# A change to a kernel

A Trainium2 kernel in raw Bass. Each change is traced through the code before it is run; then its result is given, and at the end why.

## The inputs

The reference program's inputs, by name, type and shape:

~~~text
L0_attn_x: float32 [2, 4096, 256]
L0_attn_Wq: float32 [256, 256]
L0_attn_Wk: float32 [256, 256]
L0_attn_Wv: float32 [256, 256]
L0_attn_Walpha: float32 [256, 16]
L0_attn_Wbeta: float32 [256, 16]
L0_attn_A_log: float32 [16]
L0_attn_dt_bias: float32 [16]
L0_attn_Wgate: float32 [256, 256]
L0_attn_Wout: float32 [256, 256]
L0_attn_rms_w: float32 [16]
L0_ffn_gate_w: float32 [32, 256]
L0_ffn_gate_b: float32 [32]
L0_ffn_w1: float32 [32, 257, 1024]
L0_ffn_w2: float32 [32, 1025, 256]
L0_c: float32 [2, 256]
L0_wmod: float32 [256, 1536]
L1_attn_q_w: float32 [256, 256]
L1_attn_q_b: float32 [256]
L1_attn_k_w: float32 [256, 256]
L1_attn_k_b: float32 [256]
L1_attn_v_w: float32 [256, 256]
L1_attn_v_b: float32 [256]
L1_attn_pk_w: float32 [256, 256]
L1_attn_pk_b: float32 [256]
L1_attn_pv_w: float32 [256, 256]
L1_attn_pv_b: float32 [256]
L1_ffn_gate_w: float32 [12, 256]
L1_ffn_expert_bias: float32 [12]
L1_ffn_w1: float32 [8, 512, 256]
L1_ffn_w2: float32 [8, 256, 512]
L1_c: float32 [2, 256]
L1_wmod: float32 [256, 1536]
~~~

## The kernel

This version passes the check below. Parts that the changes do not touch are left out, as marked.

~~~python
import concourse.bass as bass
from concourse import mybir
from concourse.alu_op_type import AluOpType as ALU
from contextlib import ExitStack
F32 = mybir.dt.float32
ACT = mybir.ActivationFunctionType
AX = mybir.AxisListType
AP = bass.AP
BATCH, SEQ, DIM = 2, 4096, 256
TOKENS = BATCH * SEQ
P = 128
HALVES = DIM // P
HEADS, HEAD = 16, 16
CHUNK = 16
# ... lines 15 to 17 left out
MODS = 6 * DIM
MOD_SA, MOD_CA, MOD_GA, MOD_SB, MOD_CB, MOD_GB = range(6)
START = 1
def at(signals):
    return signals + START
# ... lines 23 to 41 left out
class Chain:
    def __init__(self, engine, sem, start=0):
        self.engine, self.sem, self.start, self.steps = engine, sem, start, 0
        self.last = (sem, start)
    def wait(self):
        self.engine.wait_ge(self.last[0], at(self.last[1]))
    def done(self, instruction):
        self.steps += 1
        self.last = (self.sem, self.start + self.steps)
        return instruction.then_inc(self.sem, 1)
    def tell(self, instruction, sem, value):
        self.last = (sem, value)
        return instruction.then_inc(sem, 1)
def spread(ap, size):
    return ap.unsqueeze(len(ap.shape)).broadcast_to(list(ap.shape) + [size])
# ... lines 57 to 62 left out
def build_modulation(nc, d):
    with ExitStack() as ctx:
        sb = lambda name, shape: ctx.enter_context(nc.sbuf_tensor(name, shape, F32))
        sem = Semaphores(nc, ctx, "")
# ... lines 67 to 69 left out
        rows = sb("mod_rows", [BATCH, 2, MODS])
        tmp = sb("mod_tmp", [BATCH, 2, 2, DIM])
        out_ps = ctx.enter_context(nc.psum_tensor("mod_ps", [BATCH, 2, 4 * 512], F32))
# ... lines 73 to 75 left out
        with nc.Block() as block:
            @block.sync
            def _(sync):
# ... lines 79 to 82 left out
                for l in range(2):
                    for b in range(BATCH):
                        for g in range(GROUPS_PER_BATCH):
                            sync.dma_start(d["mod"][l, b * GROUPS_PER_BATCH + g:b * GROUPS_PER_BATCH + g + 1, :],
                                           rows[b:b + 1, l, :]).then_inc(stored, 16)
                all_steps = d["mod_steps"].shape[0]
                for step in range(all_steps):
                    b = step * BATCH // all_steps
                    sync.dma_start(d["mod_steps"][step:step + 1, :], rows[b:b + 1, 1, :]).then_inc(stored, 16)
                sync.wait_ge(stored, at(16 * (2 * GROUPS + all_steps)))
            @block.scalar
            def _(act):
# ... lines 95 to 97 left out
                for l in range(2):
                    ins = act.copy(rows[:, l, :], out_ps[:, l, 0:MODS])
                    ins.then_inc(copied, 1)
# ... lines 101 to 110 left out
            def _(vec):
# ... lines 112 to 117 left out
                for m in (MOD_GA, MOD_GB):
# ... lines 119 to 125 left out
                    ins = vec.tensor_tensor(part[:, :, m, :], tmp[:, 0], tmp[:, 1], ALU.mult)
                    if m == MOD_GB:
                        seq.tell(ins, gated, 1)
                    else:
                        seq.done(ins)
def layernorm_moments(vec, seq, x, stats, moments, scale_shift, tiles, variances_ready, variances_value):
# ... lines 132 to 145 left out
    seq.tell(vec.scalar_tensor_tensor(var, total, 1.0 / DIM, gap, ALU.mult, ALU.add), variances_ready, variances_value)
def layernorm_scale(vec, seq, x, moments, scale_shift, tiles, rooted, rooted_value, out=None):
# ... lines 148 to 151 left out
    for j in range(tiles):
        seq.done(vec.tensor_scalar(out[:, j, :], x[:, j, :], moments[:, 0, j:j + 1], scale_shift[:, 0, j:j + 1],
                                   ALU.subtract, ALU.mult))
def layernorm_steps(vec, seq, x, stats, moments, scale_shift, tiles, rooted, rooted_value, variances_ready, variances_value, out=None):
    layernorm_moments(vec, seq, x, stats, moments, scale_shift, tiles, variances_ready, variances_value)
    layernorm_scale(vec, seq, x, moments, scale_shift, tiles, rooted, rooted_value, out)
PROJ = 4 * DIM + 2 * HEADS
AB = 2 * HEADS
TILE_CHUNKS = P // CHUNK
TILES_OF_GROUP = CHUNK
TILES = TOKENS // P
PAIRS = CHUNK * CHUNK * HEADS
UNITS, WIDTH = 4, 64
QUAD = P // UNITS
def unit_column(u):
    return (u % HALVES) * P + (u // HALVES) * WIDTH
def unit_rows(dram, u, chunk, count):
    return dram[u, :, bass.ds(chunk, count), :].rearrange("t c f -> c t f")
def tile_rows(dram, tile):
    return dram[tile * P:(tile + 1) * P, :]
def build_delta_chunks(nc, d, gamma_last):
    T = CHUNK
    LN = 4
    LAST_A = TILES + 3
    B_AT, C_LAG = TILES_OF_GROUP + 4, TILES_OF_GROUP + 20
    GAMMA_AT = 6
    ITERATIONS = TILES + C_LAG + 1
    PAIR_ROW = 2 * PAIRS // T
    V, K, Q = 0, DIM, 2 * DIM
    with ExitStack() as ctx:
        sb = lambda name, shape: ctx.enter_context(nc.sbuf_tensor("dc_" + name, shape, F32))
        ps = lambda name, shape: ctx.enter_context(nc.psum_tensor("dc_" + name, shape, F32))
        sem = Semaphores(nc, ctx, "dc_")
        both = range(2)
        weights = sb("weights", [P, HALVES, PROJ])
        ident = sb("ident", [P, P])
# ... lines 188 to 194 left out
        scale = sb("scale", [P, 2, LN])
        hT = [sb(f"hT{i}", [P, HALVES, P]) for i in both]
        rows = [sb(f"rows{i}", [P, 4 * DIM]) for i in range(3)]
# ... lines 198 to 212 left out
        Z, AZ, EZ, SQ, W2, ACC, DT, ALPHA, BETA, GAMMA = range(10)
        last = sb("last", [P, HEADS, HEAD])
# ... lines 215 to 217 left out
        blocks = [sb(f"blocks{i}", [P, HEADS, 2, T]) for i in both]
# ... lines 219 to 225 left out
        consts, cleared, rate_ready = map(sem, ("consts", "cleared", "rate_ready"))
        x_in = [sem(f"x_in{i}") for i in both]
        order, order_b, var_ready, rooted, h_ready, turned, hT_ready = map(sem, ("order", "order_b", "var_ready", "rooted", "h_ready", "turned", "hT_ready"))
        vk_done, vk_copied, ab_done, ab_copied, qg_done, rows_ready = map(sem, ("vk_done", "vk_copied", "ab_done", "ab_copied", "qg_done", "rows_ready"))
        squared, small_ready, t2_done, qkT_ready, paired, half_ready, selected = map(sem, (
# ... lines 231 to 234 left out
        b_in, b_small_in, norms_rooted, beta_ready, z_ready, z_abs, z_exp, dt_ready, alpha_ready = map(sem, (
            "b_in", "b_small_in", "norms_rooted", "beta_ready", "z_ready", "z_abs", "z_exp", "dt_ready", "alpha_ready"))
        last_ready, last_turned, last_copied, fac_ready, solved, qkd_ready = map(sem, (
            "last_ready", "last_turned", "last_copied", "fac_ready", "solved", "qkd_ready"))
        fac_out, inverse_out, qkd_out = map(sem.from_zero, ("fac_out", "inverse_out", "qkd_out"))
        c_in = [sem(f"c_in{i}") for i in range(3)]
        blocks_ready, sides_ready, scaled, tile_solved, vw_copied = map(sem, ("blocks_ready", "sides_ready", "scaled", "tile_solved", "vw_copied"))
        out_done = [sem.from_zero(f"out_done{i}") for i in both]
        CONSTS = 16 * (5 + 4 * BATCH)
# ... lines 244 to 247 left out
        with nc.Block() as block:
            @block.sync
            def _(sync):
                def load_x(q):
                    if q >= 2:
                        sync.wait_ge(turned, at((q - 1) * LN))
# ... lines 254 to 267 left out
                def load_tile(c):
# ... lines 269 to 277 left out
                    sync.dma_start(c_rows[i][:, :], tile_rows(d["rows"], c)[:, 0:3 * DIM]).then_inc(c_in[i], 16)
                load_x(0)
                sync.dma_start(weights[:, :, :], d["w_proj"].rearrange("(k p) n -> p k n", p=P)).then_inc(consts, 16)
                sync.dma_start(ident[:, :], d["ident"]).then_inc(consts, 16)
# ... lines 282 to 301 left out
            def _(pool):
                def store_tile(n):
                    pool.wait_ge(rows_ready, at(n + 1))
                    pool.dma_start(tile_rows(d["rows"], n), rows[n % 3][:, :]).then_inc(rows_out[n % 3], 16)
# ... lines 306 to 313 left out
                for n in range(ITERATIONS):
# ... lines 315 to 322 left out
                    if m == TILES_OF_GROUP - 2:
                        pool.wait_ge(solved, at(g + 1))
# ... lines 325 to 337 left out
            def _(pe):
                pe.wait_ge(consts, at(CONSTS))
                def turn(n):
# ... lines 341 to 348 left out
                    mm.then_inc(turned, 1)
# ... lines 350 to 385 left out
                def turn_last(g, solves):
                    pe.wait_ge(last_ready, at(g + 1))
# ... lines 388 to 427 left out
            def _(act):
                act.wait_ge(consts, at(CONSTS))
                act.activation(rate[:, 1, :], rate[:, 0, :], ACT.Exp).then_inc(rate_ready, 1)
                def root(q):
                    act.wait_ge(var_ready, at(q + 1))
                    act.activation(scale[:, 1, :], scale[:, 0, :], ACT.Sqrt).then_inc(rooted, 1)
                def copy_turned(n):
                    act.wait_ge(turned, at(n + 1))
# ... lines 436 to 439 left out
                    for k in range(HALVES):
                        ins = act.activation(hT[n % 2][:, k, :], t1_ps[:, k * P:(k + 1) * P], ACT.Identity, bias=mod_T[:, b, 0, k:k + 1], scale=mod_T[:, b, 1, k:k + 1])
                    ins.then_inc(hT_ready, 1)
                def copy_vk(n):
# ... lines 444 to 448 left out
                    act.copy(rows[n % 3][:, 0:2 * DIM], rows_ps[:, :]).then_inc(vk_copied, 1)
                def copy_ab(n):
# ... lines 451 to 453 left out
                    act.copy(small_row[n % 2][:, 0:AB], t1_ps[:, 2 * P:2 * P + AB]).then_inc(ab_copied, 1)
                def copy_qkT(n):
# ... lines 456 to 459 left out
                    for par in range(2):
                        ins = act.activation(kz[n % 2][:, par, :, :].rearrange("p k t -> p (k t)"), t2_ps[:, 2 * P:4 * P], ACT.Copy, scale=parity[:, par:par + 1])
                    ins.then_inc(qkT_ready, 1)
                def copy_qg(n):
                    act.wait_ge(qg_done, at(n + 1))
                    act.copy(rows[n % 3][:, 2 * DIM:4 * DIM], rows_ps[:, :]).then_inc(rows_ready, 1)
                def square(n):
# ... lines 467 to 469 left out
                    act.activation(squares[n % 2][:, :], rows[n % 3][:, K:K + 2 * DIM], ACT.Square).then_inc(squared, 1)
                def take_first_half(m):
# ... lines 472 to 474 left out
                    act.activation(first_half[:, :].rearrange("p (n t) -> p n t", t=T), pair_ps[:, :, :].rearrange("p r (n c t) -> p (r n) c t", c=2, t=T)[:, :, 0, :],
                                   ACT.Copy, scale=parity[:, 0:1]).then_inc(half_ready, 1)
                def row(n):
                    return steps[:, n, :]
                def make_blocks(c):
# ... lines 480 to 482 left out
                    for par in range(2):
                        ins = act.activation(blocks[c % 2][:, :, par, :], inverse[c % 3][:, :, :], ACT.Copy, scale=parity[:, par:par + 1])
                    ins.then_inc(blocks_ready, 1)
                def copy_vw(c):
# ... lines 487 to 489 left out
                    act.copy(out[c % 2][:, 0:2 * DIM], solve_ps[:, :]).then_inc(vw_copied, 1)
                root(0)
                copy_turned(0)
                for n in range(ITERATIONS):
# ... lines 494 to 513 left out
                    if m == 1:
# ... lines 515 to 517 left out
                        act.activation(row(EZ), row(AZ), ACT.Exp, scale=-1.0).then_inc(z_exp, 1)
                    if m == 3:
                        act.wait_ge(dt_ready, at(g + 1))
                        act.activation(row(ALPHA), row(DT), ACT.Exp, scale=-1.0).then_inc(alpha_ready, 1)
                    if m == GAMMA_AT:
                        act.wait_ge(last_turned, at(g + 1))
                        act.copy(gamma_last[:, :, g * P:(g + 1) * P], solve_ps[:, 0:2 * P].rearrange("p (k c) -> p k c", k=HALVES)).then_inc(last_copied, 1)
# ... lines 525 to 529 left out
            def _(vec):
                vec.memset(decay[:, :], 0.0).then_inc(cleared, 1)
                vec.wait_ge(cleared, at(1))
                vec.memset(view(decay[:, :], [DIM + 1, T], [T, HEADS]), 1.0).then_inc(cleared, 1)
                vec.wait_ge(cleared, at(2))
                vec.wait_ge(consts, at(CONSTS))
# ... lines 536 to 546 left out
                def sum_squares(n):
# ... lines 548 to 550 left out
                    vec.tensor_reduce(small_row[n % 2][:, AB:2 * AB], squares[n % 2][:, :].rearrange("p (h e) -> p h e", e=HEAD), AX.X, ALU.add).then_inc(small_ready, 1)
                def select(m):
# ... lines 553 to 555 left out
                    for r in range(4):
# ... lines 557 to 559 left out
                        ins = vec.scalar_tensor_tensor(to, second, parity[:, 1:2], first, ALU.mult, ALU.add)
                    ins.then_inc(selected, 1)
                def heads(ap):
# ... lines 563 to 573 left out
                def sm(n):
                    return steps[:, n, :].rearrange("p (t h) -> p t h", t=T)
# ... lines 576 to 585 left out
                def invert_norms(g):
# ... lines 587 to 591 left out
                    seq_b.done(vec.tensor_scalar(roots[:, :, HEADS:AB], roots[:, :, HEADS:AB], HEAD ** -0.5, None, ALU.mult))
                def soft_plus(g):
                    vec.wait_ge(z_exp, at(g + 1))
                    seq_b.wait()
                    seq_b.done(vec.tensor_scalar(sm(SQ), sm(EZ), 2.0, None, ALU.add))
                    seq_b.wait()
                    seq_b.done(vec.reciprocal(sm(SQ), sm(SQ)))
                    seq_b.wait()
                    seq_b.done(vec.tensor_tensor(sm(SQ), sm(EZ), sm(SQ), ALU.mult))
                    seq_b.wait()
                    seq_b.done(vec.tensor_tensor(sm(W2), sm(SQ), sm(SQ), ALU.mult))
                    seq_b.wait()
                    seq_b.done(vec.tensor_scalar(sm(ACC), sm(W2), 1.0 / 15.0, None, ALU.mult))
                    for n in (13, 11, 9, 7, 5, 3):
                        seq_b.wait()
                        seq_b.done(vec.scalar_tensor_tensor(sm(ACC), sm(ACC), 1.0 / n, sm(W2), ALU.add, ALU.mult))
                    seq_b.wait()
                    seq_b.done(vec.scalar_tensor_tensor(sm(ACC), sm(ACC), 1.0, sm(SQ), ALU.add, ALU.mult))
                    seq_b.wait()
                    seq_b.done(vec.tensor_scalar(sm(Z), sm(Z), 0.0, None, ALU.max))
                    seq_b.wait()
                    seq_b.done(vec.scalar_tensor_tensor(sm(DT), sm(ACC), 2.0, sm(Z), ALU.mult, ALU.add))
                    seq_b.wait()
                    seq_b.tell(vec.tensor_tensor(sm(DT), sm(DT), rate[:, 1:2, :].broadcast_to([P, T, HEADS]), ALU.mult), dt_ready, g + 1)
                def decays(g):
                    vec.wait_ge(alpha_ready, at(g + 1))
                    if g > 0:
                        seq_b.wait()
                        seq_b.done(vec.memset(view(decay[:, :], [DIM + 1, T], [T, HEADS]), 1.0))
                    for lag in range(1, T):
                        seq_b.wait()
                        seq_b.done(vec.tensor_tensor(lag_v(decay, lag), view(decay[:, :], [DIM + 1, T - lag], [T, HEADS], offset=lag - 1),
                                                     sm(ALPHA)[:, lag:T, :], ALU.mult))
                    seq_b.wait()
                    seq_b.done(vec.tensor_tensor(sm(GAMMA), view(decay[:, :], [1, T], [T, HEADS]),
                                                 sm(ALPHA)[:, 0:1, :].broadcast_to([P, T, HEADS]), ALU.mult))
                    seq_b.wait()
                    if g > 0:
                        vec.wait_ge(last_turned, at(g))
                    seq_b.tell(vec.tensor_copy(last[:, :, :], spread(sm(GAMMA)[:, T - 1, :], HEAD)), last_ready, g + 1)
                def factors(g):
                    r_k, r_q = roots[:, :, 0:HEADS], roots[:, :, HEADS:AB]
                    f = [fac[:, :, n * HEADS:(n + 1) * HEADS] for n in range(4)]
                    vec.wait_ge(beta_ready, at(g + 1))
                    if g > 0:
                        vec.wait_ge(fac_out, 16 * g)
                    seq_b.wait()
                    seq_b.done(vec.tensor_tensor(rows_of_pairs(decay), rows_of_pairs(decay), spread(r_k, T), ALU.mult))
                    seq_b.done(vec.tensor_tensor(sm(SQ), sm(BETA), r_k, ALU.mult))
                    seq_b.done(vec.tensor_copy(f[0], sm(BETA)))
                    seq_b.done(vec.scalar_tensor_tensor(f[3], sm(GAMMA), -1.0, r_q, ALU.mult, ALU.mult))
                    seq_b.done(vec.tensor_copy(turned_view(1), r_q))
                    seq_b.wait()
                    seq_b.done(vec.tensor_scalar(turned_view(0), sm(SQ), -1.0, None, ALU.mult))
                    seq_b.done(vec.tensor_tensor(f[1], sm(SQ), sm(GAMMA), ALU.mult))
# ... lines 647 to 657 left out
                def eliminate(g, r):
# ... lines 659 to 665 left out
                    ins = vec.tensor_tensor(rest, rest, product, ALU.add)
                    if r == T - 2:
                        seq_b.tell(ins, solved, g + 1)
                    else:
                        seq_b.done(ins)
                def weigh_queries(g, step):
# ... lines 672 to 674 left out
                    else:
                        seq_b.wait()
                        seq_b.tell(vec.tensor_tensor(rows_of_pairs(qkd), rows_of_pairs(qkd), over_rows(1), ALU.mult), qkd_ready, g + 1)
# ... lines 678 to 701 left out
                        select((n - 4) // 2)
                    if 0 <= n - 1 < TILES:
                        sum_squares(n - 1)
                    if n % LN == 2 and n // LN + 1 < TILES // LN:
                        normalize(n // LN + 1)
                    c = n - C_LAG
                    if 0 <= c < TILES:
                        scale_tile(c)
                    g, m = group_at(n)
                    if m is not None:
                        work_on_group(g, m)
                vec.wait_ge(scaled, at(TILES))
# ... lines 714 to 733 stand in the diff
        consts, cleared = map(sem, ("consts", "cleared"))
# ... lines 735 to 741 stand in the diff
        state_ready = [sem(f"state_ready{b}") for b in range(BATCH)]
        primed = sem("primed")
        decay_ready = [sem(f"decay_ready{b}") for b in range(BATCH)]
        vw_v = d["vw"].rearrange("(b i p) f -> b i p f", b=BATCH, p=P)
        vw_c = d["vw"].rearrange("(b i c t) f -> b i t c f", b=BATCH, c=N, t=CHUNK)
        PAIR = BATCH_TILES // 2
        WQ_LOADS = 2 * BATCH * 16
        LOADS = 2 * UNITS * BATCH * 16
# ... lines 750 to 767 stand in the diff
                        sync.dma_start(wq_rows[i][:, b, 1, :], vw_v[b, bass.ds(tile, 1), :, 3 * DIM:4 * DIM].rearrange("a p f -> (a p) f")).then_inc(wq_in[i], 16)
                def load(tile, i):
                    for b in range(BATCH):
                        for u in range(UNITS):
                            sync.dma_start(k_rows[i][rows_of(u), b, :, :],
                                           vw_c[b, bass.ds(tile, 1), :, :, 2 * DIM + unit_column(u):2 * DIM + unit_column(u) + WIDTH].rearrange("a t c f -> (a t) c f")).then_inc(rows_in[i], 16)
                            sync.dma_start(u_rows[i][rows_of(u), b, :, :],
                                           vw_c[b, bass.ds(tile, 1), :, :, unit_column(u):unit_column(u) + WIDTH].rearrange("a t c f -> (a t) c f")).then_inc(rows_in[i], 16)
                def store(tile, i):
                    for b in range(BATCH):
                        sync.dma_start(uqs_v[:, bass.ds(tile * N + b * (CHUNKS // BATCH), N), :], solved[i][:, b, :, :]).then_inc(out_done[i], 16)
                def tile_pair(ii, left):
                    for i in both:
                        tile = ii * 2 + i
                        for b in range(BATCH):
                            sync.wait_ge(state_written[b], at((tile + 1) * N))
                        if left > 3 + i:
                            load_wq(tile + 3, 1 - i)
                        if left > 2 + i:
                            load(tile + 2, i)
                        store(tile, i)
                for i in both:
                    load_wq(i, i)
                    load(i, i)
                sync.wait_ge(turned, at(SETS))
                load_wq(2, 0)
                with sync.Fori(0, PAIR - 2) as ii:
                    tile_pair(ii, 6)
                tile_pair(PAIR - 2, 4)
                tile_pair(PAIR - 1, 2)
                for i in both:
# ... lines 799 to 842 stand in the diff
                        turn(0, 0, 0, n, k)
                with pe.Fori(0, PAIR - 1) as ii:
                    tile_pair(ii, more=True)
                tile_pair(PAIR - 1, more=False)
            @block.scalar
# ... lines 848 to 855 stand in the diff
                        act.wait_ge(gammas_ready, at((tile + 1) * BATCH))
                        for c in range(N):
# ... lines 858 to 868 stand in the diff
                with act.Fori(0, PAIR - 1) as ii:
                    tile_pair(ii, more=True)
                tile_pair(PAIR - 1, more=False)
            @block.vector
# ... lines 873 to 890 stand in the diff
                        vec.wait_ge(rows_in[i], at((ii + 1) * LOADS))
                        vec.wait_ge(out_done[i], at(ii * STORES))
                        for c in range(N):
                            for b in range(BATCH):
                                vec.wait_ge(state_read[b], at(tile * N + c + 1))
                                vec.tensor_tensor(solved[i][:, b, c, :], u_rows[i][:, b, c, :], read_ps[b][:, 0:WIDTH], ALU.subtract).then_inc(u_ready[b], 1)
                            if c == TAKE_AT and (more or i == 0):
# ... lines 898 to 905 stand in the diff
                for n in range(SETS):
                    copy_turned(0, 0, n)
                with vec.Fori(0, PAIR - 1) as ii:
                    tile_pair(ii, more=True)
                tile_pair(PAIR - 1, more=False)
BATCH_TILES = SEQ // P
def flat(tile):
    return tile.rearrange("p t f -> p (t f)")
def build_delta_outputs(nc, d):
    T = CHUNK
    LATE = T // 2
    VEC_STEPS = 13
    FIRST_LOADS = 16 * (1 + 2 * UNITS)
    with ExitStack() as ctx:
        sb = lambda name, shape: ctx.enter_context(nc.sbuf_tensor("do_" + name, shape, F32))
        ps = lambda name, shape: ctx.enter_context(nc.psum_tensor("do_" + name, shape, F32))
        sem = Semaphores(nc, ctx, "do_")
        ident = sb("ident", [P, P])
        w_out = sb("w_out", [P, HALVES, DIM])
        rms_w = sb("rms_w", [P, HEAD])
        both = range(2)
# ... lines 927 to 939 left out
        consts, order, gate_silu, gate_scaled, rms_ready, rms_rooted, o_ready = map(sem, (
            "consts", "order", "gate_silu", "gate_scaled", "rms_ready", "rms_rooted", "o_ready"))
        turned, oT_ready, projected, y_used, x_ready = map(sem, ("turned", "oT_ready", "projected", "y_used", "x_ready"))
# ... lines 943 to 945 left out
        with nc.Block() as block:
            @block.sync
            def _(sync):
                sync.dma_start(ident[:, :], d["ident"]).then_inc(consts, 16)
                sync.dma_start(w_out[:, :, :], d["w_out"].rearrange("(k p) n -> p k n", p=P)).then_inc(consts, 16)
                sync.dma_start(rms_w[:, :], d["rms_w"].partition_broadcast(P)).then_inc(consts, 16)
                def load(g):
                    i = g % 2
                    sync.dma_start(qkd[i][:, :], chunk_rows(d["qkd"], g)).then_inc(first_in[i], 16)
                    for a, tile in enumerate((u, o)):
                        for n in range(UNITS):
                            sync.dma_start(tile[i][:, :, unit_column(n):unit_column(n) + WIDTH], unit_rows(d["uqs"][:, a], n, g * P, P)).then_inc(first_in[i], 16)
                    sync.dma_start(gate[i][:, :, :], d["rows"].rearrange("(g p t) f -> g p t f", g=GROUPS, p=P)[g, :, :, 3 * DIM:4 * DIM]).then_inc(rows_in[i], 16)
# ... lines 959 to 972 left out
            def _(act):
                with act.Fori(0, GROUPS // 2) as r:
                    for parity in both:
# ... lines 976 to 980 left out
                        for j in range(T):
                            act.wait_ge(turned, at(g * T + j + 1))
                            act.wait_ge(projected, at(g * T + j - 1 if j >= 2 else g * T))
                            act.copy(flat(oT[j % 2][:, :, :]), tr_ps[j % 2][:, 0:2 * P]).then_inc(oT_ready, 1)
            @block.gpsimd
            def _(pool):
                pool.wait_ge(consts, at(48))
                with pool.Fori(0, GROUPS // 2) as r:
                    for parity in both:
                        g = r * 2 + parity
                        pool.wait_ge(gate_silu, at(g + 1))
                        rows = gate[parity][:, :, :].rearrange("p t (h e) -> p (t h) e", e=HEAD)
                        pool.tensor_tensor(rows, rows, rms_w[:, :].unsqueeze(1).broadcast_to([P, T * HEADS, HEAD]), ALU.mult).then_inc(gate_scaled, 1)
            @block.tensor
            def _(pe):
                pe.wait_ge(consts, at(48))
                with pe.Fori(0, GROUPS // 2) as r:
                    for parity in both:
# ... lines 999 to 1010 left out
                        for j in range(T + 1):
                            if j < T:
# ... lines 1013 to 1015 left out
                                mm.then_inc(turned, 1)
# ... lines 1017 to 1067 left out
EXPERTS, TOP, HIDDEN = 32, 8, 1024
HC = HIDDEN // P
def build_token_choice(nc, d, merged, chosen):
    T = CHUNK
# ... lines 1072 to 1075 left out
    with ExitStack() as ctx:
        sb = lambda name, shape: ctx.enter_context(nc.sbuf_tensor("tc_" + name, shape, F32))
        ps = lambda name, shape: ctx.enter_context(nc.psum_tensor("tc_" + name, shape, F32))
        sem = Semaphores(nc, ctx, "tc_")
        both = range(2)
        ident = sb("ident", [P, P])
# ... lines 1082 to 1106 left out
        consts, order, shifted, weights_ready, var_ready, rooted, h_ready, turned, hT_ready = map(sem, (
            "consts", "order", "shifted", "weights_ready", "var_ready", "rooted", "h_ready", "turned", "hT_ready"))
        routed, logits_out, peak_ready, exp_done, chosen_ready, chosen_turned, chosen_copied, part_done, part_ready, summed, merged_out = map(sem, (
            "routed", "logits_out", "peak_ready", "exp_done", "chosen_ready", "chosen_turned", "chosen_copied", "part_done", "part_ready", "summed", "merged_out"))
        x_in = [sem(f"x_in{i}") for i in both]
        CONSTS = 16 * (4 + BATCH + 4 * BATCH)
        sem.start()
        with nc.Block() as block:
            @block.sync
            def _(sync):
# ... lines 1117 to 1121 left out
                sync.dma_start(ident[:, :], d["ident"]).then_inc(consts, 16)
# ... lines 1123 to 1134 left out
            def _(pe):
                pe.wait_ge(consts, at(CONSTS))
# ... lines 1137 to 1140 left out
                def turn(q, half):
# ... lines 1142 to 1148 left out
                    mm.then_inc(turned, 1)
# ... lines 1150 to 1192 left out
            def _(act):
                act.wait_ge(consts, at(CONSTS))
# ... lines 1195 to 1197 left out
                def copy_turned(q):
                    for half in range(2):
                        n = q * 2 + half
                        act.wait_ge(turned, at(n + 1))
                        if q >= 2:
                            act.wait_ge(routed, at(q - 1))
                        act.copy(hT[q % 2][:, :, half * 2 * P:(half + 1) * 2 * P], tr_ps[n % 2][:, :].rearrange("p (k t) -> p k t", k=HALVES)).then_inc(hT_ready, 1)
# ... lines 1205 to 1225 left out
                for n in range(GROUPS):
# ... lines 1227 to 1230 left out
                    act.copy(chosen_T[:, i * T:(i + 1) * T, :].rearrange("p t e -> p (t e)"), ch_ps[n % 2][:, :]).then_inc(chosen_copied, 1)
            @block.vector
            def _(vec):
                vec.wait_ge(consts, at(CONSTS))
# ... lines 1235 to 1242 left out
                def normalize(g):
# ... lines 1244 to 1249 left out
                    for j in range(T):
                        ins = vec.tensor_scalar(h[:, g, j, :], x[g % 2][:, j, :], moments[:, 0, j:j + 1], ss[:, 0, j:j + 1], ALU.subtract, ALU.mult)
# ... lines 1252 to 1292 left out
def build_experts(nc, d, merged, expert_out):
# ... lines 1294 to 1297 left out
    with ExitStack() as ctx:
        sb = lambda name, shape: ctx.enter_context(nc.sbuf_tensor("ex_" + name, shape, F32))
        ps = lambda name, shape: ctx.enter_context(nc.psum_tensor("ex_" + name, shape, F32))
        sem = Semaphores(nc, ctx, "ex_")
        both = range(2)
# ... lines 1303 to 1308 left out
        rows = sb("rows", [P, HIDDEN])
# ... lines 1310 to 1315 left out
        consts, cleared, picked_ready, up_done, rows_ready, rows_turned, h_ready, gelu_ready, down_done, outs_ready, outs_turned, finished = map(sem, (
# ... lines 1317 to 1410 left out
    T = CHUNK
    with ExitStack() as ctx:
        sb = lambda name, shape: ctx.enter_context(nc.sbuf_tensor("sc_" + name, shape, F32))
        ps = lambda name, shape: ctx.enter_context(nc.psum_tensor("sc_" + name, shape, F32))
        sem = Semaphores(nc, ctx, "sc_")
# ... lines 1416 to 1478 left out
STEP = NT * P
STEPS = SEQ // STEP
ALL_STEPS = BATCH * STEPS
# ... lines 1482 to 1488 left out
ZERO_TILES = 4
# ... lines 1490 to 1505 left out
def build_window_attention(nc, d, logits):
# ... lines 1507 to 1510 left out
    with ExitStack() as ctx:
        sb = lambda name, shape, dt=F32: ctx.enter_context(nc.sbuf_tensor("wa_" + name, shape, dt))
        ps = lambda name, shape: ctx.enter_context(nc.psum_tensor("wa_" + name, shape, F32))
        sem = Semaphores(nc, ctx, "wa_")
        ident = sb("ident", [P, P])
# ... lines 1516 to 1524 left out
        both = range(2)
# ... lines 1526 to 1561 left out
        consts, cleared, order, var_ready, rooted, h_ready = map(sem, ("consts", "cleared", "order", "var_ready", "rooted", "h_ready"))
        h_in, x_in, x_out = ([sem(f"{n}{i}") for i in both] for n in ("h_in", "x_in", "x_out"))
        turned, hT_ready, wide_done, wide_out, carried, v_done, v_used, o_done, o_used = map(sem, (
# ... lines 1565 to 1568 left out
        CONSTS = 16 * 15
# ... lines 1570 to 1573 left out
        with nc.Block() as block:
            @block.sync
            def _(sync):
                for tile, name in ((ident, "ident"), (ones, "ones"), (means, "means"), (nears, "nears"), (col_bias, "col_bias"),
                                   (band, "band"), (keep, "keep")):
# ... lines 1579 to 1617 left out
            def _(pe):
                pe.wait_ge(consts, at(CONSTS))
                pe.wait_ge(cleared, at(CLEARED))
                def turn(it, i):
# ... lines 1622 to 1719 left out
            def _(act):
# ... lines 1721 to 1740 left out
                def copy_wide(it, i, n):
                    act.wait_ge(wide_done, at(it * WIDE + n + 1))
                    m = n % 2
                    if n < 2:
                        ins = act.copy(phT[:, m, 1:1 + STEP], wide_ps[m][:, :])
                    else:
                        which = (n - 2) // 2
                        to = (qT[i][:, m, :], kT[i][:, m, WINDOW:WINDOW + STEP], pT[i][:, m, :])[which]
                        ins = act.activation(to, wide_ps[m][:, :], ACT.Identity, bias=col_bias[:, which, m:m + 1])
# ... lines 1750 to 1778 left out
                for n in range(SLOT_TILES // ZERO_TILES):
                    rows = d["xs"][n * ZERO_TILES * P:(n + 1) * ZERO_TILES * P, :]
# ... lines 1781 to 1807 left out
            def _(vec):
# ... lines 1809 to 1922 left out
                last = ALL_STEPS - 1
# ... lines 1924 to 1934 left out
        sb = lambda name, shape, dt=F32: ctx.enter_context(nc.sbuf_tensor("sl_" + name, shape, dt))
        ps = lambda name, shape: ctx.enter_context(nc.psum_tensor("sl_" + name, shape, F32))
        sem = Semaphores(nc, ctx, "sl_")
        before = sb("before", [P, P])
# ... lines 1939 to 1962 left out
        consts, order, either_ready, counted, gap_ready, gap_exp, found = map(sem, (
            "consts", "order", "either_ready", "counted", "gap_ready", "gap_exp", "found"))
# ... lines 1965 to 2071 left out
        sb = lambda name, shape, dt=F32: ctx.enter_context(nc.sbuf_tensor("dp_" + name, shape, dt))
        sem = Semaphores(nc, ctx, "dp_")
# ... lines 2074 to 2117 left out
def build_slot_experts(nc, d, route):
    tile_expert = route["tile_expert"]
    AHEAD = 2
    with ExitStack() as ctx:
        sb = lambda name, shape, dt=F32: ctx.enter_context(nc.sbuf_tensor("se_" + name, shape, dt))
        ps = lambda name, shape: ctx.enter_context(nc.psum_tensor("se_" + name, shape, F32))
        sem = Semaphores(nc, ctx, "se_")
        both = range(2)
        ident = sb("ident", [P, P])
# ... lines 2127 to 2135 left out
        consts = sem("consts")
# ... lines 2137 to 2253 left out
def build_combine(nc, d, route):
    slots, shares, pass_w = route["slots"], route["shares"], route["pass_w"]
    VEC_STEPS, PREPARE_STEPS = 30, 2
    with ExitStack() as ctx:
        sb = lambda name, shape, dt=F32: ctx.enter_context(nc.sbuf_tensor("cb_" + name, shape, dt))
        sem = Semaphores(nc, ctx, "cb_")
        both = range(2)
# ... lines 2261 to 2266 left out
        cleared, order, to_ready, passed = map(sem, ("cleared", "order", "to_ready", "passed"))
# ... lines 2268 to 2339 left out
        sb = lambda name, shape, dt=F32: ctx.enter_context(nc.sbuf_tensor("mx_" + name, shape, dt))
# ... lines 2341 to 2365 left out
def constants():
# ... lines 2367 to 2375 left out
    tables = {
        "ident": np.eye(P),
        "block_mask": np.tile(np.kron(np.eye(WIDTH // HEAD), np.ones((HEAD, HEAD))), (P // WIDTH, 1)),
# ... lines 2379 to 2437 left out
~~~

## The check

Each version is built for the chip and then run in the instruction-level simulator with its race detector on. The run must end, and the outputs must be finite and agree with the reference within bounds. A version can fail by a data race, a semaphore race, a deadlock, NaN or inf, wrong values, a read of memory that it has not written, or a refusal by the build. The simulator fills memory that was never written with NaN and refuses most reads of bytes that still belong to an earlier tile.

## Change 1, to the kernel above

~~~diff
--- before.py
+++ after.py
@@ -714,20 +714,22 @@
 BATCH_TILES = SEQ // P
 def build_state_scan(nc, d, gamma_last):
     N = TILE_CHUNKS
+    BLOCK = 2 * HEAD
+    SIDES = WIDTH // BLOCK
     with ExitStack() as ctx:
         sb = lambda name, shape: ctx.enter_context(nc.sbuf_tensor("ss_" + name, shape, F32))
         ps = lambda name, shape: ctx.enter_context(nc.psum_tensor("ss_" + name, shape, F32))
         sem = Semaphores(nc, ctx, "ss_")
         both = range(2)
         ident = sb("ident", [P, P])
-        block_mask = sb("block_mask", [P, WIDTH])
+        block_mask = sb("block_mask", [P, BLOCK])
         wq_rows = [sb(f"wq_rows{i}", [P, BATCH, 2, DIM]) for i in both]
         k_rows = [sb(f"k_rows{i}", [P, BATCH, N, WIDTH]) for i in both]
         u_rows = [sb(f"u_rows{i}", [P, BATCH, N, WIDTH]) for i in both]
         solved = [sb(f"solved{i}", [P, BATCH, N, WIDTH]) for i in both]
-        wq = [sb(f"wq{i}", [P, BATCH, UNITS, N, 2 * CHUNK]) for i in both]
+        wq = [sb(f"wq{i}", [P, BATCH, HALVES, N, 2 * CHUNK]) for i in both]
         gammas = [sb(f"gammas{i}", [P, BATCH, HALVES, N]) for i in both]
-        state = [sb(f"state{b}", [P, HALVES, WIDTH]) for b in range(BATCH)]
+        state = [sb(f"state{b}", [P, HALVES, BLOCK]) for b in range(BATCH)]
         turn_ps = [ps(f"turn_ps{i}", [P, HALVES, 2 * P]) for i in both]
         read_ps = [ps(f"read_ps{b}", [P, 512]) for b in range(BATCH)]
         write_ps = [ps(f"write_ps{b}", [P, HALVES, 512]) for b in range(BATCH)]
@@ -735,7 +737,7 @@
         rows_in = [sem(f"rows_in{i}") for i in both]
         wq_in = [sem(f"wq_in{i}") for i in both]
         out_done = [sem(f"out_done{i}") for i in both]
-        turned, wq_low, wq_high, gammas_ready = map(sem, ("turned", "wq_low", "wq_high", "gammas_ready"))
+        turned, wq_first, wq_second, gammas_ready = map(sem, ("turned", "wq_first", "wq_second", "gammas_ready"))
         state_read = [sem(f"state_read{b}") for b in range(BATCH)]
         u_ready = [sem(f"u_ready{b}") for b in range(BATCH)]
         state_written = [sem(f"state_written{b}") for b in range(BATCH)]
@@ -750,18 +752,27 @@
         STORES = BATCH * 16
         uqs_v = d["uqs"].rearrange("u a t c f -> (u a t) c f")
         SETS = BATCH * 2
+        CONSTS = (1 + P // BLOCK) * 16
         TURN_AT, COPY_AT, TAKE_AT = 1, 2, 7
         def rows_of(u):
             return slice(u * QUAD, u * QUAD + CHUNK)
-        def side_of(u):
-            return slice(u // HALVES * WIDTH, (u // HALVES + 1) * WIDTH)
+        def state_of(u, s):
+            g = u // HALVES * SIDES + s
+            return slice(g * BLOCK, (g + 1) * BLOCK)
+        def columns_of(s):
+            return slice(s * BLOCK, (s + 1) * BLOCK)
+        def blocks():
+            for turn in range(SIDES):
+                for u in range(UNITS):
+                    yield u, (u + turn) % SIDES, u % HALVES
         sem.start()
         with nc.Block() as block:
             @block.sync
             def _(sync):
                 sync.dma_start(ident[:, :], d["ident"]).then_inc(consts, 16)
-                sync.dma_start(block_mask[:, :], d["block_mask"]).then_inc(consts, 16)
-                sync.wait_ge(cleared, at(4))
+                for g in range(P // BLOCK):
+                    sync.dma_start(block_mask[g * BLOCK:(g + 1) * BLOCK, :], d["block_mask"][g * BLOCK:(g + 1) * BLOCK, columns_of(g % SIDES)]).then_inc(consts, 16)
+                sync.wait_ge(cleared, at(2))
                 def load_wq(tile, i):
                     for b in range(BATCH):
                         sync.dma_start(wq_rows[i][:, b, 0, :], vw_v[b, bass.ds(tile, 1), :, DIM:2 * DIM].rearrange("a p f -> (a p) f")).then_inc(wq_in[i], 16)
@@ -799,44 +810,46 @@
                     sync.wait_ge(out_done[i], at(PAIR * STORES))
             @block.tensor
             def _(pe):
-                pe.wait_ge(consts, at(32))
+                pe.wait_ge(consts, at(CONSTS))
                 def turn(tile, i, pair, n, k):
                     if n == 0 and k == 0:
                         pe.wait_ge(wq_in[i], at((pair + 1) * WQ_LOADS))
                     if n >= 2 and k == 0:
-                        pe.wait_ge(wq_low, at(tile * SETS + n - 1))
-                        pe.wait_ge(wq_high, at(tile * SETS + n - 1))
+                        pe.wait_ge(wq_first, at(tile * SETS + n - 1))
+                        pe.wait_ge(wq_second, at(tile * SETS + n - 1))
                     mm = pe.transpose(turn_ps[n % 2][:, k, 0:P], wq_rows[i][:, n // 2, n % 2, k * P:(k + 1) * P], ident[:, :])
                     if k == HALVES - 1:
                         mm.then_inc(turned, 1)
                 def tile_pair(ii, more):
                     for i in both:
                         tile = ii * 2 + i
-                        pe.wait_ge(wq_low, at((tile + 1) * SETS))
-                        pe.wait_ge(wq_high, at((tile + 1) * SETS))
+                        pe.wait_ge(wq_first, at((tile + 1) * SETS))
+                        pe.wait_ge(wq_second, at((tile + 1) * SETS))
                         for c in range(N):
+                            now = at(tile * N + c + 1)
+                            pe.wait_ge(state_ready[0], now)
                             turning = TURN_AT <= c < TURN_AT + SETS and (more or i == 0)
                             for b in range(BATCH):
-                                pe.wait_ge(state_ready[b], at(tile * N + c + 1))
-                                for u in range(UNITS):
-                                    k = u % HALVES
-                                    mm = pe.matmul(read_ps[b][u * QUAD:(u + 1) * QUAD, 0:WIDTH], wq[i][:, b, u, c, :], state[b][:, k, :], start=True, stop=True, skip_group_check=True)
+                                pe.wait_ge(consts, at(CONSTS))
+                                pe.wait_ge(state_ready[b], now)
+                                for u, s, k in blocks():
+                                    mm = pe.matmul(read_ps[b][u * QUAD:(u + 1) * QUAD, columns_of(s)], wq[i][state_of(u, s), b, k, c, :], state[b][state_of(u, s), k, :], start=True, stop=True, skip_group_check=True)
                                 mm.then_inc(state_read[b], 1)
                             if turning:
                                 turn(tile + 1, 1 - i, ii + i, c - TURN_AT, 0)
                             for b in range(BATCH):
-                                pe.wait_ge(decay_ready[b], at(tile * N + c + 1))
-                                pe.wait_ge(u_ready[b], at(tile * N + c + 1))
-                                for u in range(UNITS):
-                                    k = u % HALVES
-                                    mm = pe.matmul(write_ps[b][side_of(u), k, 0:WIDTH], k_rows[i][rows_of(u), b, c, :], solved[i][rows_of(u), b, c, :], start=False, stop=True, skip_group_check=True)
+                                pe.wait_ge(consts, at(CONSTS))
+                                pe.wait_ge(decay_ready[b], now)
+                                pe.wait_ge(u_ready[b], now)
+                                for u, s, k in blocks():
+                                    mm = pe.matmul(write_ps[b][state_of(u, s), k, 0:BLOCK], k_rows[i][rows_of(u), b, c, columns_of(s)], solved[i][rows_of(u), b, c, columns_of(s)], start=False, stop=True, skip_group_check=True)
                                 mm.then_inc(state_written[b], 1)
                             if turning:
                                 turn(tile + 1, 1 - i, ii + i, c - TURN_AT, 1)
                 for b in range(BATCH):
                     pe.wait_ge(state_ready[b], at(1))
                     for k in range(HALVES):
-                        mm = pe.matmul(write_ps[b][:, k, 0:WIDTH], ident[:, :], state[b][:, k, :], start=True, stop=True, skip_group_check=True)
+                        mm = pe.matmul(write_ps[b][:, k, 0:BLOCK], ident[:, :], state[b][:, k, :], start=True, stop=True, skip_group_check=True)
                 mm.then_inc(primed, 1)
                 for n in range(SETS):
                     for k in range(HALVES):
@@ -848,8 +861,8 @@
             def _(act):
                 def copy_turned(tile, i, n):
                     act.wait_ge(turned, at(tile * SETS + n + 1))
-                    act.copy(wq[i][side_of(0), n // 2, 0:HALVES, :, n % 2 * CHUNK:(n % 2 + 1) * CHUNK],
-                             turn_ps[n % 2][side_of(0), :, 0:P].rearrange("p k (c t) -> p k c t", c=N)).then_inc(wq_low, 1)
+                    act.copy(wq[i][:, n // 2, 0, :, n % 2 * CHUNK:(n % 2 + 1) * CHUNK],
+                             turn_ps[n % 2][:, 0, 0:P].rearrange("p (c t) -> p c t", c=N)).then_inc(wq_first, 1)
                 def tile_pair(ii, more):
                     for i in both:
                         tile = ii * 2 + i
@@ -858,11 +871,10 @@
                             for b in range(BATCH):
                                 act.wait_ge(state_ready[b], at(tile * N + c + 1))
                                 for k in range(HALVES):
-                                    ins = act.activation(write_ps[b][:, k, 0:WIDTH], state[b][:, k, :], ACT.Copy, scale=gammas[i][:, b, k, c:c + 1])
+                                    ins = act.activation(write_ps[b][:, k, 0:BLOCK], state[b][:, k, :], ACT.Copy, scale=gammas[i][:, b, k, c:c + 1])
                                 ins.then_inc(decay_ready[b], 1)
                             if COPY_AT <= c < COPY_AT + SETS and (more or i == 0):
                                 copy_turned(tile + 1, 1 - i, c - COPY_AT)
-                act.wait_ge(cleared, at(4))
                 for n in range(SETS):
                     copy_turned(0, 0, n)
                 act.wait_ge(primed, at(1))
@@ -873,18 +885,17 @@
             def _(vec):
                 for i in both:
                     vec.memset(u_rows[i][:, :, :, :], 0.0).then_inc(cleared, 1)
-                    vec.memset(wq[i][:, :, :, :, :], 0.0).then_inc(cleared, 1)
                 for b in range(BATCH):
                     vec.memset(state[b][:, :, :], 0.0).then_inc(state_ready[b], 1)
-                vec.wait_ge(consts, at(32))
+                vec.wait_ge(consts, at(CONSTS))
                 def take_gammas(tile, i, used):
                     for b in range(BATCH):
                         vec.wait_ge(decay_ready[b], at(used * N))
                         vec.tensor_copy(gammas[i][:, b, :, :], gamma_last[:, :, bass.ds(tile * N + b * (CHUNKS // BATCH), N)]).then_inc(gammas_ready, 1)
                 def copy_turned(tile, i, n):
                     vec.wait_ge(turned, at(tile * SETS + n + 1))
-                    vec.tensor_copy(wq[i][side_of(HALVES), n // 2, HALVES:UNITS, :, n % 2 * CHUNK:(n % 2 + 1) * CHUNK],
-                                    turn_ps[n % 2][side_of(HALVES), :, 0:P].rearrange("p k (c t) -> p k c t", c=N)).then_inc(wq_high, 1)
+                    vec.tensor_copy(wq[i][:, n // 2, 1, :, n % 2 * CHUNK:(n % 2 + 1) * CHUNK],
+                                    turn_ps[n % 2][:, 1, 0:P].rearrange("p (c t) -> p c t", c=N)).then_inc(wq_second, 1)
                 def tile_pair(ii, more):
                     for i in both:
                         tile = ii * 2 + i
@@ -898,8 +909,8 @@
                                 take_gammas(tile + 1, 1 - i, tile)
                             for b in range(BATCH):
                                 vec.wait_ge(state_written[b], at(tile * N + c + 1))
-                                vec.tensor_tensor(state[b][:, :, :], write_ps[b][:, :, 0:WIDTH],
-                                                  block_mask[:, :].unsqueeze(1).broadcast_to([P, HALVES, WIDTH]), ALU.mult).then_inc(state_ready[b], 1)
+                                vec.tensor_tensor(state[b][:, :, :], write_ps[b][:, :, 0:BLOCK],
+                                                  block_mask[:, :].unsqueeze(1).broadcast_to([P, HALVES, BLOCK]), ALU.mult).then_inc(state_ready[b], 1)
                             if COPY_AT <= c < COPY_AT + SETS and (more or i == 0):
                                 copy_turned(tile + 1, 1 - i, c - COPY_AT)
                 take_gammas(0, 0, 0)
~~~

### Trace

1. The hunks, all inside `build_state_scan`.
- Adds `BLOCK = 32`, `SIDES = 2`. `block_mask` becomes [128, 32], `wq` has `HALVES` in place of `UNITS`, `state` becomes [128, 2, 32].
- Renames `wq_low`, `wq_high` to `wq_first`, `wq_second`.
- Adds `CONSTS = (1 + 4) * 16 = 80`, `state_of`, `columns_of`, `blocks`; loads `block_mask` in four DMAs; sync waits `cleared` at(2).
- Tensor: new waits; read and write matmuls become eight 32-wide blocks each; priming matmuls are 32 columns wide.
- Scalar `copy_turned` reads `turn_ps[n % 2][:, 0, 0:P]` on all partitions.
- Scalar decay write is 32 columns wide; its `cleared` wait goes.
- Vector: the `wq` memset goes; `copy_turned` reads `turn_ps[n % 2][:, 1, 0:P]` on all partitions.
- Vector state update is 32 columns wide.

2. Counts. One `ident` DMA and four mask DMAs give 5 × 16 = 80 = `CONSTS`, waited for in full by tensor and vector. `cleared` now gets one increment per `i`, two in all, and sync waits at(2). Before there were four, matching the old at(4). The repeated `pe.wait_ge(consts, at(CONSTS))` and `pe.wait_ge(state_ready[0], now)` are satisfied waits that add no cycle. No deadlock arises from these.

3. Mask contents. The table is `kron(eye(4), ones(16,16))` tiled twice, so row p has ones in columns ((p % 64) // 16) × 16 onward for 16 columns. For g = 0, rows 0–31 take columns 0:32. For g = 1, rows 32–63 take columns 32:64, which hold heads 2 and 3. For g = 2 and g = 3 the pattern repeats on rows 64–127. Each block is a two-head diagonal, which is right for a 32 × 32 state block. All 128 partitions are written.

4. The removed `wq` memset and scalar's `cleared` wait. Does any matmul read unwritten `wq`? Scalar writes `wq[i][:, n // 2, 0, :, n % 2 * 16 : ...]` and vector writes the same with index 1, for n = 0..3. That covers b = 0, 1, both k, all eight chunks, columns 0:16 and 16:32, all partitions. `pe.wait_ge(wq_first, at((tile + 1) * SETS))` and its twin stand before the reads. The scalar wait only ordered its copies after that memset, so it goes with it safely.

5. PSUM layout. `turn_ps[i]` is [128, 2, 256] fp32: 2 × 256 × 4 = 2048 bytes per partition, one bank's worth. k = 0 sits at bytes 0–511 and k = 1 at bytes 1024–1535. The total is 2 × 2 KiB for `turn_ps`, 2 × 2 KiB for `read_ps`, 2 × 4 KiB for `write_ps`, which is 16 KiB, all eight banks. Allocated in that order with nothing spare, each `turn_ps` is exactly one bank, and both halves k share it. `write_ps[b][:, k]` has a bank per k.

6. The two copies out of `turn_ps`. Before the change scalar read `turn_ps[n % 2][side_of(0), :, 0:P]`, partitions 0–63, and vector read `side_of(HALVES)`, partitions 64–127: one bank, different quadrants. Now scalar reads `turn_ps[n % 2][:, 0, 0:P]` and vector reads `turn_ps[n % 2][:, 1, 0:P]`, both on partitions 0–127 of the same bank. Is anything between them? Scalar has `act.wait_ge(turned, at(tile * SETS + n + 1))`, vector has `vec.wait_ge(turned, at(tile * SETS + n + 1))`, the same value. Only tensor waits on `wq_first` and `wq_second`; neither copy waits on the other. In the prologue, tile 0, n = 0: both wait `turned` at(1), raised by the k = 1 transpose, and both read `turn_ps[0]`. Scalar's `act.wait_ge(primed, at(1))` comes after its four copies. Vector runs `take_gammas(0, 0, 0)` and then its copies, and scalar waits on `gammas_ready` only inside `tile_pair`. The Trainium skill, page "PSUM — Partial Sum Buffer", states that two different engines on one bank × quadrant raise a collision, a ScalarE read against a VectorE read included, even at disjoint columns, while different quadrants run clean. The pair is therefore an unordered bank conflict, on n = 0 to 3 of the prologue.

7. The same pair in the loop. At c = 2..5 scalar copies after its decay write for chunk c, and vector copies after its state update for chunk c. Vector's update waits `state_written`, which follows `decay_ready` from scalar, but that increment precedes scalar's copy. Scalar's copy n has no increment that vector waits for before its own copy n. The conflict recurs on every tile that turns.

8. Read matmuls. `blocks()` yields (u, s) = (0,0), (1,1), (2,0), (3,1), (0,1), (1,0), (2,1), (3,0). The row groups g = u // 2 × 2 + s are 0, 1, 2, 3, 1, 0, 3, 2, and the output quadrant is u: 0, 1, 2, 3, 0, 1, 2, 3. Operands are [32, 32], both starting at partition 32g, output [32, 32]: legal tile positions. All eight go to the single bank `read_ps[b]`, and each quadrant is written twice, from different row groups (quadrant 0 from g = 0, then g = 1), with no wait between. The same skill page says that TensorE writes from different row tiles of one tiling mode into one bank × quadrant collide. This is a second conflict, met at tile 0, c = 0, after the prologue. On values, the second `start=True` clears bits and not data, so columns 0:32 survive and all 64 columns are written.

9. Write matmuls. The row group is u, rows 32u..32u+15, and the output quadrant is g in bank k = u % 2. Bank 0 gets (u=0, g=0), (2,2), (0,1), (2,3); bank 1 gets (1,1), (3,3), (1,0), (3,2). Each bank × quadrant is written once per chunk. The priming matmul with `start=True` sets the bits on columns 0:32 of all quadrants in each bank, so `start=False` adds onto scalar's decayed state. Features match: unit u, side s is column k × 128 + (u // 2) × 64 + 32s, which is partition 32g of half k. The transposed `wq` half k carries feature k × 128 + p on partition p, so the reads of step 8 agree too.

10. Vector state update. It reads `write_ps[b][:, :, 0:BLOCK]` after `state_written[b]`, one PSUM input and one SBUF broadcast, shapes [128, 2, 32]. Scalar's next write waits `state_ready[b]`. This order is unchanged and holds.

11. Weighing. Counts, coverage and arithmetic hold, SBUF use shrinks, and no printed operand is illegal. Two PSUM faults remain. First met is step 6: the scalar and vector copies of `turn_ps[0]` in the prologue, unordered on every schedule since no semaphore links them. The row-tile writes into `read_ps[b]` of step 8 come later and are of the same class. The forecast is a failure by PSUM bank conflict, a data race.

Verdict before the run: it fails with a data race (chance of passing: 14 in 100).

### Result

The version failed with a data race.

~~~text
PsumBankConflict: PSUM bank conflict (core 0): Activation READ(ss_turn_ps0) and the earlier DVE READ(ss_turn_ps0) both use PSUM bank 0, partitions 0-31, and nothing orders them: the earlier instruction is DVE instruction #906 and engine Activation is only synchronized with DVE instructions through #903.
Prior Instruction I-17416 : DVE TensorCopy wait:S[ss_turned]>=2 out=[dt.float32@ss_wq0_set+256:[[1024, 128], [32, 8], [1, 16]]] in=[dt.float32@ss_turn_ps0_set+256:[[512, 128], [1, 128]]]  update:S[ss_wq_second]++1
Current Instruction I-17099 : ACT TensorCopy wait:S[ss_turned]>=2 out=[dt.float32@ss_wq0_set:[[1024, 128], [32, 8], [1, 16]]] in=[dt.float32@ss_turn_ps0_set:[[512, 128], [1, 128]]]  update:S[ss_wq_first]++1
~~~

## Trying a fix

Step 6 found this: the message's ACT `TensorCopy` into `ss_wq0_set` and DVE `TensorCopy` #906 both read `ss_turn_ps0`, bank 0, partitions 0-31, ordered only through #903. Splitting copies by partition restores disjoint quadrants. Step 8's row-tile overlap in `read_ps[b]` gets a completion wait.

~~~diff
--- before.py
+++ after.py
@@ -738,5 +738,5 @@
         wq_in = [sem(f"wq_in{i}") for i in both]
         out_done = [sem(f"out_done{i}") for i in both]
-        turned, wq_first, wq_second, gammas_ready = map(sem, ("turned", "wq_first", "wq_second", "gammas_ready"))
+        turned, wq_first, wq_second, gammas_ready, half_read = map(sem, ("turned", "wq_first", "wq_second", "gammas_ready", "half_read"))
         state_read = [sem(f"state_read{b}") for b in range(BATCH)]
         u_ready = [sem(f"u_ready{b}") for b in range(BATCH)]
@@ -834,4 +834,7 @@
                                 pe.wait_ge(state_ready[b], now)
                                 for u, s, k in blocks():
+                                    if (u, s) == (0, 1):
+                                        mm.then_inc(half_read, 1)
+                                        pe.wait_ge(half_read, at((tile * N + c) * BATCH + b + 1))
                                     mm = pe.matmul(read_ps[b][u * QUAD:(u + 1) * QUAD, columns_of(s)], wq[i][state_of(u, s), b, k, c, :], state[b][state_of(u, s), k, :], start=True, stop=True, skip_group_check=True)
                                 mm.then_inc(state_read[b], 1)
@@ -862,6 +865,6 @@
                 def copy_turned(tile, i, n):
                     act.wait_ge(turned, at(tile * SETS + n + 1))
-                    act.copy(wq[i][:, n // 2, 0, :, n % 2 * CHUNK:(n % 2 + 1) * CHUNK],
-                             turn_ps[n % 2][:, 0, 0:P].rearrange("p (c t) -> p c t", c=N)).then_inc(wq_first, 1)
+                    act.copy(wq[i][0:WIDTH, n // 2, :, :, n % 2 * CHUNK:(n % 2 + 1) * CHUNK],
+                             turn_ps[n % 2][0:WIDTH, :, 0:P].rearrange("p k (c t) -> p k c t", c=N)).then_inc(wq_first, 1)
                 def tile_pair(ii, more):
                     for i in both:
@@ -895,6 +898,6 @@
                 def copy_turned(tile, i, n):
                     vec.wait_ge(turned, at(tile * SETS + n + 1))
-                    vec.tensor_copy(wq[i][:, n // 2, 1, :, n % 2 * CHUNK:(n % 2 + 1) * CHUNK],
-                                    turn_ps[n % 2][:, 1, 0:P].rearrange("p (c t) -> p c t", c=N)).then_inc(wq_second, 1)
+                    vec.tensor_copy(wq[i][WIDTH:P, n // 2, :, :, n % 2 * CHUNK:(n % 2 + 1) * CHUNK],
+                                    turn_ps[n % 2][WIDTH:P, :, 0:P].rearrange("p k (c t) -> p k c t", c=N)).then_inc(wq_second, 1)
                 def tile_pair(ii, more):
                     for i in both:
~~~

The copies now use partitions 0–63 and 64–127, different quadrants, and together still fill both halves of `wq`. The added wait counts one increment per state, chunk and tile, raised by an earlier matmul of the same engine, so it cannot deadlock. The remaining risk is the register-held count, the extra semaphore, or a fault in the 32-wide blocks that the first conflict hid. That risk is modest. Chance of passing: 84 in 100.

The patched version passed the check.

The pass confirms that partitions 0–63 and 64–127 keep the two copies apart and that `wq` is still filled; it was not run on a chip. This cures the conflict, with both engines copying and the 32-wide blocks kept. The `half_read` wait orders the last four reads of a state after the first four, which the row-tile rule of step 8 asks for on a chip. As no run tested that hunk alone, the pass does not show that the check needs it.

## Why change 1 failed

The Trainium skill, page "PSUM — Partial Sum Buffer", states the deciding rule: two engines must not use one bank × quadrant at once, even as two readers at disjoint columns. Before the change, `side_of(0)` and `side_of(HALVES)` protected these copies without a wait between the engines. A chip is harmed when the reads overlap: status 1004 and mostly wrong data.

The trace in hindsight. Step 6 decided it. Step 5 assumed the allocation order and bank alignment; the message confirms only that `turn_ps0` lies in bank 0, with a row of 512 and offset 256. The first run stopped in the prologue, so it showed neither the recurrence of step 7 nor the row-tile conflict of step 8. The patched version passed with a wait added at step 8's place, which leaves open whether the check would have reported that conflict; the rule for a chip does not depend on it. The mask and feature layout of steps 3 and 9 stand unchanged in the patched version, whose outputs agree with the reference. In step 2, `pe.wait_ge(state_ready[0], now)` need not be satisfied already when it is met: it is the same wait that the loop makes for b = 0, only earlier, so it still adds no cycle. In step 8, columns 0:32 are the ones that survive the second `start=True` only in quadrants 0 and 2; in quadrants 1 and 3 `blocks()` gives side 1 first, so there columns 32:64 survive. All 64 columns are still written.

To carry over. When a change alters how two of TensorE, ScalarE and VectorE share PSUM, compute the banks and 32-partition quadrants that each touches. Accesses of two engines to one bank × quadrant, two reads included, need an order between them even at disjoint columns; under this rule, accesses in different quadrants or different banks need none.
